# A change to a kernel

A Trainium2 kernel in raw Bass. Each change is traced through the code before it is run; then its result is given, and at the end why.

## The inputs

The reference program's inputs, by name, type and shape:

~~~text
L0_attn_x: float32 [8, 256, 256]
L0_attn_w_qkv: float32 [768, 256]
L0_attn_w_lr: float32 [6, 256]
L0_attn_w_o: float32 [256, 256]
L0_attn_w0: float32 [2, 128, 128]
L0_attn_w1: float32 [2, 128, 128]
L0_attn_w2: float32 [2, 128, 128]
L0_attn_o_norm_w: float32 [128]
L0_ffn_gate_w: float32 [16, 256]
L0_ffn_w13: float32 [16, 352, 256]
L0_ffn_w2: float32 [16, 256, 176]
L0_ffn_sw13: float32 [704, 256]
L0_ffn_sw2: float32 [256, 352]
L0_c: float32 [8, 256]
L0_wmod: float32 [256, 1536]
~~~

## The kernel

This version passes the check below. Parts that the changes do not touch are left out, as marked.

~~~python
import math
import struct
from contextlib import ExitStack
import concourse.bass as bass
from concourse import mybir
F32 = mybir.dt.float32
F32R = mybir.dt.float32r
BF16 = mybir.dt.bfloat16
ALU = mybir.AluOpType
ACT = mybir.ActivationFunctionType
AX = mybir.AxisListType
P = 128
B, L, D = 8, 256, 256
T = B * L
NT = T // P
TPB = L // P
BLK = 512
NBLK = T // BLK
KC = D // P
NH, HD = 2, 128
QKV = 3 * D
NLR = 3 * NH
NMAT = B * NH * 3
MPG = BLK // P
NGRP = NMAT // MPG
E, I, TOPK = 16, 176, 6
# ... lines 27 to 29 left out
CPG = 5
# ... lines 31 to 34 left out
LN_EPS = 1e-5
L2_EPS = 1e-5
BASE_LR = 0.01
BASE_LR_INV = BASE_LR + math.log(-math.expm1(-BASE_LR))
NS_COEFFS = [(4.0848, -6.8946, 2.927), (3.9505, -6.3029, 2.6377), (3.7418, -5.5913, 2.3037),
             (2.8769, -3.1427, 1.2046), (2.8366, -3.0525, 1.2012)]
NS_STEPS = len(NS_COEFFS)
SA, CA, GA, SB_, CB, GB = range(6)
# ... lines 43 to 47 left out
NS = [tuple(as_bf16(v) for v in abc) for abc in NS_COEFFS]
def build(nc, x_d, c_d, wmod_d, qkvw_d, w02_d, w1_d, wnat_d, wo_d, onw_d, gate_d, sel_d, ident_d, moew_d, out_d):
    ctx = ExitStack()
    with ctx:
# ... lines 52 to 61 left out
        def sb(name, shape, dt):
            n = 1
            for s in shape[1:]:
                n *= s
            return at(name, shape, dt, region(n * (2 if dt == BF16 else 4)))
        K16 = T * 2 * 4
# ... lines 68 to 71 left out
        R_qT = region(K16)
        R_kT = region(K16)
        R_vT = region(K16)
        R_dw = region(NMAT * P * 4)
        R_x1T = R_kT + NMAT * P * 4
        R_tmp = region(32768)
# ... lines 78 to 80 left out
        qk = at("qk", [P, 2 * NH, NT, P], F32, R_q)
        v = at("v", [P, NH, NT, P], F32, R_v)
        qT = at("qT", [P, NH, T], F32, R_qT)
        kT = at("kT", [P, NH, T], F32, R_kT)
        vT = at("vT", [P, NH, T], F32, R_vT)
        h1T = at("h1T", [P, KC, T], F32, R_dw)
        dw = at("dw", [P, NMAT, P], F32, R_dw)
        X = at("X", [P, NMAT, P], BF16, R_q)
        WT = at("WT", [P, NMAT, P], F32, R_kT)
        h2T = at("h2T", [P, KC, T], F32, R_qT)
        x1T = at("x1T", [P, KC, T], F32, R_x1T)
        h2hi = at("h2hi", [P, KC, T], F32R, R_x1T + K16)
        assert R_x1T + 2 * K16 == R_dw + NMAT * P * 4
        h2lo = at("h2lo", [P, KC, T], F32R, R_q)
        wog = at("wog", [P, B, NH, D], F32, R_wo)
        whi = [at("whi0", [P, CPG, WCOLS], F32R, R_k), at("whi1", [P, CPG, WCOLS], F32R, R_wo)]
        wlo = [at("wlo0", [P, CPG, WCOLS], F32R, R_v), at("wlo1", [P, CPG, WCOLS], F32R, R_x)]
        def carve(start, names):
            made, where = [], start
            for name, shape, dt in names:
                n = 2 if dt == BF16 else 4
                for s in shape[1:]:
                    n *= s
# ... lines 104 to 117 stand in the diff
        s_sb, hid, dhb, dgb, kl0, kl2, vl1 = ([tb[i], tb[7 + i]] for i in range(7))
        sg, u = tb[14], tb[15]
        (XT, Ar, Br), end = carve(R_tmp, [
            ("XT", [P, NMAT, P], BF16), ("Ar", [P, 2, BLK], BF16), ("Br", [P, 2, BLK], BF16)])
        assert end <= R_wo
        (g_sb, gh, osq, oT), end = carve(R_tmp, [
            ("g_sb", [P, 2, NH, L], F32), ("gh", [P, 2, NH, L], F32), ("osq", [P, 2, NH, L], F32), ("oT", [P, 2, NH, L], F32)])
        assert end <= R_tmp + 20480
        (ex, pe, top8, rep, msk, cmb, r1, r2, c3), end = carve(R_tmp, [
# ... lines 127 to 129 left out
        (sgm, am, pm, ahi, alo), end = carve(R_kT, [
            ("sgm", [P, 2, BLK], F32), ("am", [P, 2, BLK], F32), ("pm", [P, 3, BLK], F32)] + [
            ("ahi", [P, 3, BLK], F32R), ("alo", [P, 2, BLK], F32R)])
        assert end <= R_x1T
        (raw,), end = carve(R_tmp + 20480, [("raw", [P, 2, WCOLS], F32)])
        assert end <= R_wo
        ident = sb("ident", [P, P], F32)
        identb = sb("identb", [P, P], BF16)
        aI = sb("aI", [P, NS_STEPS, P], BF16)
# ... lines 139 to 145 left out
        scT = sb("scT", [P, KC, B], F32)
        modc = sb("modc", [P, 6, KC, B], F32)
        gab = sb("gab", [P, KC, B], F32)
        gsg = sb("gsg", [P, KC, B], F32)
        onw = sb("onw", [P, 1], F32)
# ... lines 151 to 161 stand in the diff
        lrs = sb("lrs", [P, NT, NLR], F32)
        lrq = sb("lrq", [P, NT, NLR], F32)
        lrp = sb("lrp", [P, NT, NLR], F32)
        lr = sb("lr", [P, NT, NLR], F32)
        fss = sb("fss", [P, NMAT], F32)
        fnb = sb("fnb", [P, NMAT], BF16)
        finv = sb("finv", [P, NMAT], F32)
# ... lines 169 to 175 stand in the diff
        oss = sb("oss", [P, NT * NH], F32)
        rr = sb("rr", [P, NT * NH], F32)
        mx = sb("mx", [P, NT], F32)
        sm = sb("sm", [P, NT], F32)
        junk = sb("junk", [P, P], F32)
        banks = [ctx.enter_context(nc.psum_tensor(f"ps{i}", [P, 2 * BLK], F32)) for i in range(4)]
# ... lines 182 to 191 stand in the diff
            "f_ps", "f_sd", "f_b", "f_inv", "x_init", "t_ps", "t_sb", "a_ps", "a_sb", "b_ps", "b_sb", "x_ps", "x_sb",
            "w_ok", "wt_ps", "wt_sb", "rss_ok", "ws_chain", "w_scale",
            "gh_ps", "g_ok", "gh_ok", "o_ps", "o_ok", "osq_ok", "oss_ps", "oss_v", "rr_ok", "y_ps", "x1a", "x1_ok",
            "x1t_ps", "x1t_ok", "stat2", "agg2", "var2", "rs2_ok", "xn2_ok", "tr2_ps", "h2_ok", "hi_ok", "lo_ok",
            "lg_ps", "rt", "rt_ex", "c3_ok", "c3_ps", "c3T_ok",
            "w_hi", "w_prep", "e_up", "e_sg", "e_a", "e_p", "e_hi", "e_lo", "e_dn", "y_acc")}
        block = ctx.enter_context(nc.Block())
        def bc(ap, n):
            return ap.to_broadcast(list(ap.shape[:-1]) + [n])
# ... lines 201 to 207 left out
            return bank(4 + i).rearrange("p (m d) -> p m d", d=P)
        def xt_ps(m):
            return bank(6 + m % 2).bitcast(BF16)[:, 0:BLK].rearrange("p (a d) -> p a d", d=P)
        def c3_ps(blk):
            return bank(4 + blk % 2).bitcast(BF16)[0:SPLITS * CROWS, 0:BLK]
# ... lines 213 to 220 stand in the diff
            sp.dma_start(sel[:, :, :], sel_d).then_inc(S["ld_sel"], 16)
            sp.wait_ge(S["dw_ps"], B)
            for j in range(CH):
                if j >= 2:
                    sp.wait_ge(S["w_prep"], j - 1)
                sp.dma_start(raw[:, j % 2, :], moew_d[:, j, :]).then_inc(S[f"ld_raw{j % 2}"], 16)
            for i in range(NBLK):
                sp.wait_ge(S["y_acc"], 2 * KC * ((NWG - 1) * NBLK + i + 1))
                sp.dma_start(out_d[:, :, i * BLK:(i + 1) * BLK], x1T[:, :, i * BLK:(i + 1) * BLK]).then_inc(S["st_out"], 16)
            sp.wait_ge(S["st_out"], 16 * NBLK)
        @block.gpsimd
        def _(po):
# ... lines 233 to 242 stand in the diff
                i, t = b % 2, b * TPB
                if b >= 2:
                    po.wait_ge(S["dw_ps"], b - 1)
                for h in range(NH):
                    for dst, j in ((kl0, 0), (kl2, 2)):
                        out = dst[i][:, :, :].rearrange("p (t h) d -> p t h d", h=NH)[:, :, h, :]
                        po.tensor_tensor(out, qk[:, NH + h, t:t + TPB, :], bc(lr[:, t:t + TPB, 3 * h + j:3 * h + j + 1], P),
                                         ALU.mult).then_inc(S["b_kl"], 1)
                po.wait_ge(S["b_u"], b + 1)
                po.tensor_tensor(u[:, :, :], s_sb[i][:, :, :], u[:, :, :], ALU.subtract).then_inc(S["b_ds"], 1)
            def split_weights(j):
                wg, c = divmod(j, CPG)
                if c == 0:
                    if wg == 0:
                        po.wait_ge(S["x_init"], NGRP)
                        po.wait_ge(S["dw_ps"], B)
                    elif wg == 1:
                        po.wait_ge(S["y_ps"], NT)
                        po.wait_ge(S["tr2_ps"], B)
                    else:
                        po.wait_ge(S["e_dn"], (wg - 1) * NBLK * CPG)
                po.wait_ge(S[f"ld_raw{j % 2}"], 16 * (j // 2 + 1))
                po.tensor_copy(whi[wg % 2][:, c, :], raw[:, j % 2, :]).then_inc(S["w_hi"], 1)
                po.wait_ge(S["w_hi"], j + 1)
                po.tensor_tensor(wlo[wg % 2][:, c, :], raw[:, j % 2, :], whi[wg % 2][:, c, :].bitcast(F32),
                                 ALU.subtract).then_inc(S["w_prep"], 1)
            for j in range(CPG):
                split_weights(j)
            for g in range(NGRP):
                po.wait_ge(S["x_sb"], NGRP * (NS_STEPS - 1) + g + 1)
                wv = dw[:, g * MPG:(g + 1) * MPG, :]
                po.tensor_tensor(wv, wv, X[:, g * MPG:(g + 1) * MPG, :], ALU.add).then_inc(S["w_ok"], 1)
# ... lines 275 to 289 stand in the diff
                b = s - 1
                if b >= 0:
                    po.wait_ge(S["oss_v"], b + 1)
                    po.tensor_tensor(rr[:, 4 * b:4 * b + 4], oss[:, 4 * b:4 * b + 4], mhalf[:, :], ALU.pow).then_inc(S["rr_ok"], 1)
                if s + 2 < B:
                    row_scales(s + 2)
                if b >= 0:
                    t = TPB * b
                    po.wait_ge(S["var2"], b + 1)
                    po.tensor_tensor(rstd[:, t:t + TPB], var2[:, t:t + TPB], mhalf[:, 0:TPB], ALU.pow).then_inc(S["rs2_ok"], 1)
            for j in range(CPG, CH):
# ... lines 301 to 345 stand in the diff
                    m = b * 6 + h * 3
                    if h == 0:
                        ac.wait_ge(S["dw_ps"], b + 1)
                    ac.activation(dw[:, m:m + 3, :], bank(6 + h)[:, 0:3 * P].rearrange("p (a d) -> p a d", d=P),
                                  ACT.Copy).then_inc(S["dw_sb"], 1)
            def grad_squares(b):
                ac.wait_ge(S["xb_ok"], b + 1)
                for m in range(b * 6, b * 6 + 6):
                    if m:
                        ac.wait_ge(S["f_ss"], m)
                    ac.activation(junk[:, :], X[:, m, :], ACT.Square, bias=zero[:, :], accum_out=fss[:, m:m + 1]).then_inc(S["f_ss"], 1)
            for b in range(B):
# ... lines 358 to 361 left out
                ac.activation(s_sb[i][:, :, :], gate_ps(i), ACT.Sigmoid, bias=zero[:, :]).then_inc(S["sig"], 1)
# ... lines 363 to 376 left out
            ac.activation(fnb[:, :], bank(0)[:, 0:NMAT], ACT.Sqrt, bias=zero[:, :]).then_inc(S["f_sd"], 1)
            for g in range(NGRP):
                ac.wait_ge(S["t_ps"], g + 1)
                ac.activation(XT[:, g * MPG:(g + 1) * MPG, :], xt_ps(g), ACT.Copy).then_inc(S["t_sb"], 1)
            for r in range(NGRP * NS_STEPS + 2):
                n = r
                if n < NGRP * NS_STEPS:
# ... lines 384 to 386 left out
                    ac.activation(Ar[:, n % 2, :], bank(n % 2), ACT.Copy, scale=NS[n // NGRP][1]).then_inc(S["a_sb"], 1)
                n = r - 2
                if n >= 0:
                    g = n % NGRP
                    ac.wait_ge(S["x_ps"], n + 1)
                    ac.activation(X[:, g * MPG:(g + 1) * MPG, :], bank(4 + n % 2).rearrange("p (a d) -> p a d", d=P),
                                  ACT.Copy).then_inc(S["x_sb"], 1)
            def row_squares(b):
                ac.wait_ge(S["w_ok"], (6 * b + 5) // MPG + 1)
                for m in range(6 * b, 6 * b + 6):
                    if m:
                        ac.wait_ge(S["rss_ok"], m)
                    ac.activation(junk[:, :], dw[:, m, :], ACT.Square, bias=zero[:, :], accum_out=rows[:, m:m + 1]).then_inc(S["rss_ok"], 1)
            row_squares(0)
            row_squares(1)
            for s in range(B + 3):
                b = s - 1
                if 0 <= b < B:
# ... lines 405 to 407 left out
                    ac.activation(osq[:, b % 2, :, :], oT[:, b % 2, :, :], ACT.Square, bias=zero[:, :]).then_inc(S["osq_ok"], 1)
                b = s
                if b < B:
                    ac.wait_ge(S["gh_ps"], b + 1)
                    ac.wait_ge(S["w_scale"], b + 1)
                    if b >= 2:
                        ac.wait_ge(S["gh_ok"], NH * (b - 1))
                    for h in range(NH):
                        ac.activation(g_sb[:, b % 2, h, :], bank(2)[:, h * L:(h + 1) * L], ACT.Silu,
                                      scale=wsc[:, b, 3 * h:3 * h + 1], bias=zero[:, :]).then_inc(S["g_ok"], 1)
                b = s - 3
                if b >= 0:
# ... lines 420 to 425 stand in the diff
                    ac.wait_ge(S["h2_ok"], KC * (b + 1))
                    ac.activation(h2hi[:, :, tok], h2T[:, :, tok], ACT.Copy).then_inc(S["hi_ok"], 1)
                for b in (2 * s + 2, 2 * s + 3):
                    if b < B:
                        row_squares(b)
                b = s - 2
                if 0 <= b < B:
                    ac.wait_ge(S["x1t_ps"], b + 1)
                    ac.wait_ge(S["rss_ok"], NMAT)
                    ac.activation(x1T[:, :, b * L:(b + 1) * L], bank(6).rearrange("p (c t) -> p c t", c=KC), ACT.Copy).then_inc(S["x1t_ok"], 1)
            ac.wait_ge(S["rt"], 2)
            ac.activation(ex[:, :, :], ex[:, :, :], ACT.Exp, bias=zero[:, :]).then_inc(S["rt_ex"], 1)
            for blk in range(NBLK):
                ac.wait_ge(S["c3_ps"], blk + 1)
                ac.activation(c3T[:, blk * BLK:(blk + 1) * BLK], c3_ps(blk), ACT.Copy).then_inc(S["c3T_ok"], 1)
            NU = NWG * NBLK * CPG
            def high(n):
# ... lines 443 to 445 left out
                ac.activation(ahi[:, n % 3, :], pm[:, n % 3, :], ACT.Copy).then_inc(S["e_hi"], 1)
            for n in range(NU):
# ... lines 448 to 450 left out
                ac.activation(sgm[:, n % 2, :], bank(n % 2), ACT.Silu, bias=zero[:, :]).then_inc(S["e_sg"], 1)
                if n >= 1:
                    high(n - 1)
            high(NU - 1)
# ... lines 455 to 515 stand in the diff
                pe_.wait_ge(S["b_dg"], b + 1)
                pe_.wait_ge(S["b_kl"], 4 * (b + 1))
                pe_.wait_ge(S["b_vl"], 4 * (b + 1))
                if b >= 1:
                    pe_.wait_ge(S["dw_sb"], NH * b)
                for h in range(NH):
                    for j, (left, right) in enumerate(((dgb, kl0), (vl1, hid), (dhb, kl2))):
                        for tl in range(TPB):
                            last = mm(bank(6 + h)[:, j * P:(j + 1) * P], left[i][:, tl * NH + h, :], right[i][:, tl * NH + h, :],
                                      start=(tl == 0), stop=(tl == TPB - 1))
                last.then_inc(S["dw_ps"], 1)
            for b in range(B):
                i = b % 2
                if b < 2:
                    pe_.wait_ge(S["at_sb_v"], NBLK * NH)
                    pe_.wait_ge(S["at_sb_a"], 2 * NBLK * NH)
# ... lines 532 to 544 left out
            mm(bank(0)[:, 0:NMAT], ones[:, :], fss[:, :], start=True, stop=True).then_inc(S["f_ps"], 1)
# ... lines 546 to 673 left out
            def down(n):
                wg, blk, c = n // (NBLK * CPG), n // CPG % NBLK, n % CPG
# ... lines 676 to 684 left out
            def up(n):
                wg, blk, c = n // (NBLK * CPG), n // CPG % NBLK, n % CPG
# ... lines 687 to 689 left out
                if wg == 0 and c == 0:
                    pe_.wait_ge(S["lo_ok"], BLK // L * (blk + 1))
# ... lines 692 to 700 left out
            def combine(n):
                wg, blk, c = n // (NBLK * CPG), n // CPG % NBLK, n % CPG
                mm(bank(4 + n % 2), sel[:, wg * CPG + c, :], c3T[:, blk * BLK:(blk + 1) * BLK], start=True, stop=True).then_inc(S["e_up"], 1)
# ... lines 704 to 706 left out
            for blk in range(NBLK):
                if blk >= 2:
                    pe_.wait_ge(S["c3T_ok"], blk - 1)
                for i in range(4):
                    last = pe_.transpose(c3_ps(blk)[:, i * P:(i + 1) * P], c3[:, blk * 4 + i, :], identb[:, :])
                last.then_inc(S["c3_ps"], 1)
            pe_.wait_ge(S["c3T_ok"], NBLK)
            pe_.wait_ge(S["ld_sel"], 16)
# ... lines 715 to 722 left out
        def _(ve):
            ve.memset(zero[:, :], 0.0).then_inc(S["const"], 1)
            ve.memset(eps[:, :], LN_EPS).then_inc(S["const"], 1)
            ve.memset(ones[:, :], 1.0).then_inc(S["const"], 1)
# ... lines 727 to 749 stand in the diff
                ve.wait_ge(done, base + 2)
# ... lines 751 to 797 stand in the diff
                nonlocal n_c
                n_c += 1
                ins.then_inc(S["lr_c"], 1)
                ve.wait_ge(S["lr_c"], n_c)
            step(ve.tensor_scalar(lrp[:, :, :], lra[:, :, :], 2.0, None, ALU.add))
            step(ve.reciprocal(lrp[:, :, :], lrp[:, :, :]))
            step(ve.tensor_tensor(lrs[:, :, :], lra[:, :, :], lrp[:, :, :], ALU.mult))
            step(ve.tensor_tensor(lrq[:, :, :], lrs[:, :, :], lrs[:, :, :], ALU.mult))
            step(ve.tensor_scalar(lrp[:, :, :], lrq[:, :, :], 1.0 / 15, None, ALU.mult))
            for k in (13, 11, 9, 7, 5, 3):
                step(ve.scalar_tensor_tensor(out=lrp[:, :, :], in0=lrp[:, :, :], scalar=1.0 / k, in1=lrq[:, :, :], op0=ALU.add, op1=ALU.mult))
# ... lines 809 to 818 stand in the diff
            for b in range(B):
                i = b % 2
                ve.wait_ge(S["sig"], b + 1)
                if b >= 2:
# ... lines 823 to 825 left out
                ve.tensor_tensor(sg[:, :, :], s_sb[i][:, :, :], gate_ps(i), ALU.mult).then_inc(S["b_sg"], 1)
                ve.wait_ge(S["b_sg"], b + 1)
                ve.scalar_tensor_tensor(out=u[:, :, :], in0=s_sb[i][:, :, :], scalar=-1.0, in1=sg[:, :, :], op0=ALU.add, op1=ALU.mult).then_inc(S["b_u"], 1)
                ve.tensor_tensor(hid[i][:, :, :], sg[:, :, :], hid_ps(i), ALU.mult).then_inc(S["b_hid"], 1)
                ve.tensor_tensor(dhb[i][:, :, :], sg[:, :, :], dh_ps(i), ALU.mult).then_inc(S["b_dhb"], 1)
                ve.wait_ge(S["b_ds"], b + 1)
                ve.tensor_tensor(dgb[i][:, :, :], u[:, :, :], hid_ps(i), ALU.mult).then_inc(S["b_t"], 1)
                ve.wait_ge(S["b_t"], b + 1)
                ve.tensor_tensor(dgb[i][:, :, :], dgb[i][:, :, :], dh_ps(i), ALU.mult).then_inc(S["b_dg"], 1)
# ... lines 835 to 838 left out
            ve.tensor_scalar(fnb[:, :], fnb[:, :], 1e-7, None, ALU.add).then_inc(S["f_b"], 1)
            ve.wait_ge(S["f_b"], 1)
            ve.reciprocal(finv[:, :], fnb[:, :]).then_inc(S["f_inv"], 1)
            ve.wait_ge(S["f_inv"], 1)
            for g in range(NGRP):
                Xg = X[:, g * MPG:(g + 1) * MPG, :]
                ve.tensor_tensor(Xg, Xg, bc(finv[:, g * MPG:(g + 1) * MPG].rearrange("p (a o) -> p a o", o=1), P), ALU.mult).then_inc(S["x_init"], 1)
            NR = NGRP * NS_STEPS
            for r in range(NR + 5):
                n = r - 1
                if 0 <= n < NR:
# ... lines 850 to 853 left out
                    ve.scalar_tensor_tensor(out=Br[:, n % 2, :], in0=bank(2 + n % 2), scalar=c_ / (b_ * b_), in1=Ar[:, n % 2, :],
                                            op0=ALU.mult, op1=ALU.add).then_inc(S["b_sb"], 1)
# ... lines 856 to 865 left out
            for s in range(B + 3):
                b = s - 1
                if 0 <= b < B:
# ... lines 869 to 871 left out
                    for h in range(NH):
                        ve.tensor_scalar(oT[:, b % 2, h, :], bank(4)[:, h * L:(h + 1) * L], wsc[:, b, 3 * h + 1:3 * h + 2],
                                         None, ALU.mult).then_inc(S["o_ok"], 1)
                b = s
                if b < B:
                    ve.wait_ge(S["w_scale"], b + 1)
                    if b >= 2:
                        ve.wait_ge(S["o_ps"], b - 1)
                    for h in range(NH):
                        ve.wait_ge(S["g_ok"], NH * b + h + 1)
                        ve.scalar_tensor_tensor(out=gh[:, b % 2, h, :], in0=bank(3)[:, h * L:(h + 1) * L], scalar=wsc[:, b, 3 * h + 2:3 * h + 3],
                                                in1=g_sb[:, b % 2, h, :], op0=ALU.mult, op1=ALU.mult).then_inc(S["gh_ok"], 1)
                b = s - 1
                if 0 <= b < B:
                    cols = slice(4 * b, 4 * b + 4)
                    ve.wait_ge(S["oss_ps"], b + 1)
                    ve.tensor_scalar(oss[:, cols], bank(7)[:, cols], 1.0 / HD, LN_EPS, ALU.mult, ALU.add).then_inc(S["oss_v"], 1)
                b = s - 2
                if 0 <= b < B:
                    ve.wait_ge(S["rs2_ok"], b + 1)
                    ve.wait_ge(S["x1t_ps"], b + 1)
                    for t in range(b * TPB, (b + 1) * TPB):
                        ve.tensor_scalar(x[:, t, :], x[:, t, :], mv[:, t, 0:1], rstd[:, t:t + 1], ALU.subtract, ALU.mult).then_inc(S["xn2_ok"], 1)
                b = s - 1
                if 0 <= b < B:
                    ve.wait_ge(S["rr_ok"], b + 1)
                    tiles = range(b * TPB, (b + 1) * TPB)
                    for h, done in enumerate(("x1a", "x1_ok")):
                        for t in tiles:
                            ve.wait_ge(S["y_ps"] if h == 0 else S["x1a"], t + 1)
                            ve.scalar_tensor_tensor(out=x[:, t, :], in0=bank(5 * (t % TPB))[:, h * D:(h + 1) * D], scalar=rr[:, t * NH + h:t * NH + h + 1],
                                                    in1=x[:, t, :], op0=ALU.mult, op1=ALU.add).then_inc(S[done], 1)
                    for t in tiles:
                        ve.wait_ge(S["x1_ok"], t + 1)
                        ve.bn_stats(st[:, t, :], x[:, t, :]).then_inc(S["stat2"], 1)
# ... lines 907 to 910 left out
                    ve.tensor_scalar(var2[:, b * TPB:(b + 1) * TPB], mv[:, b * TPB:(b + 1) * TPB, 1], LN_EPS, None, ALU.add).then_inc(S["var2"], 1)
# ... lines 912 to 959 left out
            def add_y(q):
                blk = q % NBLK
# ... lines 962 to 983 left out
def kernel(**inputs):
# ... lines 985 to 991 left out
    wnat = np.stack([m[h] for h in range(NH) for m in (w0, w1, w2)], 1)
# ... lines 993 to 1027 left out
~~~

## The check

Each version is built for the chip and then run in the instruction-level simulator with its race detector on. The run must end, and the outputs must be finite and agree with the reference within bounds. A version can fail by a data race, a semaphore race, a deadlock, NaN or inf, wrong values, a read of memory that it has not written, or a refusal by the build. The simulator fills memory that was never written with NaN and refuses most reads of bytes that still belong to an earlier tile.

## Change 1, to the kernel above

~~~diff
--- before.py
+++ after.py
@@ -104,14 +104,12 @@
                 made.append(at(name, shape, dt, where))
                 where += (n + 31) // 32 * 32
             return made, where
-        (wmod, xn, sq, ohot, garow, gaab, gasg), end = carve(R_tmp, [
+        (wmod, xn, sq, ohot, garow, gaab, gasg, woT, wnat), end = carve(R_tmp, [
             ("wmod", [P, KC, 6 * D], F32), ("xn", [P, 4, D], F32), ("sq", [P, 2, BLK], F32), ("ohot", [B, B, P], F32),
-            ("garow", [B, D], F32), ("gaab", [B, D], F32), ("gasg", [B, D], F32)])
+            ("garow", [B, D], F32), ("gaab", [B, D], F32), ("gasg", [B, D], F32), ("woT", [P, NH, D], F32), ("wnat", [P, 6, P], F32)])
         assert end <= R_wo
-        (qkvw,), end = carve(R_qT, [("qkvw", [P, KC, QKV + NLR], F32)])
-        assert end <= R_kT
-        (woT, wnat), end = carve(end, [("woT", [P, NH, D], F32), ("wnat", [P, 6, P], F32)])
-        assert end <= R_kT
+        (qkvw,), end = carve(R_dw + K16, [("qkvw", [P, KC, QKV + NLR], F32)])
+        assert end <= R_tmp
         names = [(f"{n}{i}", [P, 4, P], F32) for i in range(2) for n in ("s_", "hid", "dhb", "dgb", "kl0", "kl2", "vl1")]
         tb, end = carve(R_tmp, names + [("sg", [P, 4, P], F32), ("u", [P, 4, P], F32)])
         assert end <= R_wo
@@ -151,11 +149,13 @@
         eps = sb("eps", [P, 1], F32)
         zero = sb("zero", [P, 1], F32)
         wss = sb("wss", [P, 6], F32)
+        wnorm = sb("wnorm", [P, 6], F32)
         st = sb("st", [P, NT, 6], F32)
         mv = sb("mv", [P, NT, 2], F32)
         rstd = sb("rstd", [P, NT], F32)
         var2 = sb("var2", [P, NT], F32)
         ss = sb("ss", [P, 2 * NH, NT], F32)
+        qkn = sb("qkn", [P, 2 * NH, NT], F32)
         rn = sb("rn", [P, 2 * NH, NT], F32)
         lrz = sb("lrz", [P, NT, NLR], F32)
         lra = sb("lra", [P, NT, NLR], F32)
@@ -169,7 +169,7 @@
         rows = sb("rows", [P, NMAT], F32)
         rowsn = sb("rowsn", [P, NMAT], F32)
         rowsi = sb("rowsi", [P, NMAT], F32)
-        half = sb("half", [P, 6], F32)
+        half = sb("half", [P, 16], F32)
         mhalf = sb("mhalf", [P, 4], F32)
         mone = sb("mone", [P, 6], F32)
         wsc = sb("wsc", [P, B, 6], F32)
@@ -182,10 +182,10 @@
         def bank(i):
             return banks[i // 2][:, (i % 2) * BLK:(i % 2 + 1) * BLK]
         S = {n: sem(n) for n in (
-            "ld_x0", "ld_x1", "ld_mod", "ld_qkv", "ld_c", "ld_wn", "ld_w", "ld_sel", "ld_raw0", "ld_raw1", "st_out",
-            "const", "silu_c", "mod_ps", "mod_sb", "mod_ok", "ohot_ok", "ga_ps", "ga_sb", "ga_ok", "gb_ps", "gb_done", "wn_ss",
-            "stat1", "stat", "sd", "rs_ok", "xn_ok", "tr_ps", "h1_ok",
-            "qkv_ps", "qk_sb", "v_sb", "sq_ok", "ss_ok", "nrm", "nrm_ok", "sc_k", "sc_q", "at_ps", "at_sb_a", "at_sb_v",
+            "ld_xa", "ld_xb", "ld_xc", "ld_mod", "ld_mod2", "ld_id", "ld_qkv", "ld_c", "ld_wn", "ld_w", "ld_sel", "ld_raw0", "ld_raw1", "st_out",
+            "const", "silu_c", "mod_ps", "mod_sb", "mod_ok", "ohot_ok", "ga_ps", "ga_sb", "ga_ok", "wo_ok", "gb_ps", "gb_done", "wn_ss", "wn_ok",
+            "stat1", "agg1", "var1", "rs_ok", "xn_ok", "tr_ps", "h1_ok",
+            "qkv_ps", "qk_sb", "v_sb", "sq_ok", "ss_ok", "nrm", "nrm_e", "nrm_ok", "sc_k", "sc_q", "at_ps", "at_sb_a", "at_sb_v",
             "lr_z", "lr_e", "lr_c", "lr_ok",
             "up_ps", "sig", "b_sg", "b_u", "b_ds", "b_dhb", "b_hid", "b_t", "b_dg", "b_kl", "b_vl", "dw_ps", "dw_sb",
             "xb_ok", "f_ss",
@@ -213,8 +213,9 @@
         @block.sync
         def _(sp):
             sp.dma_start(cT[:, :, :], c_d).then_inc(S["ld_c"], 16)
-            sp.dma_start(wmod[:, :, :], wmod_d).then_inc(S["ld_mod"], 16)
-            sp.dma_start(x[:, NT // 2:, :], x_d[:, NT // 2:, :]).then_inc(S["ld_x1"], 16)
+            sp.dma_start(x[:, 0:4, :], x_d[:, 0:4, :]).then_inc(S["ld_xa"], 16)
+            sp.dma_start(x[:, 4:8, :], x_d[:, 4:8, :]).then_inc(S["ld_xb"], 16)
+            sp.dma_start(x[:, 8:, :], x_d[:, 8:, :]).then_inc(S["ld_xc"], 16)
             sp.dma_start(w02[:, :, :], w02_d).then_inc(S["ld_w"], 16)
             sp.dma_start(w1s[:, :, :], w1_d).then_inc(S["ld_w"], 16)
             sp.dma_start(gatew[:, :, :], gate_d).then_inc(S["ld_w"], 16)
@@ -233,10 +234,24 @@
             po.dma_start(wnat[:, :, :], wnat_d).then_inc(S["ld_wn"], 16)
             po.dma_start(woT[:, :, :], wo_d).then_inc(S["ld_wn"], 16)
             po.dma_start(onw[:, :], onw_d).then_inc(S["ld_wn"], 16)
-            po.wait_ge(S["nrm_ok"], 1)
-            for t in range(NT):
-                q_t = qk[:, 0:NH, t, :]
-                po.tensor_tensor(q_t, q_t, bc(rn[:, 0:NH, t:t + 1], P), ALU.mult).then_inc(S["sc_q"], 1)
+            po.wait_ge(S["const"], 6)
+            def inverse_deviation(blk):
+                po.wait_ge(S["var1"], blk + 1)
+                po.tensor_tensor(rstd[:, blk * 4:blk * 4 + 4], var2[:, blk * 4:blk * 4 + 4], mhalf[:, :], ALU.pow).then_inc(S["rs_ok"], 1)
+            for blk in range(NBLK - 1):
+                inverse_deviation(blk)
+            po.wait_ge(S["wn_ss"], 6)
+            po.tensor_tensor(wnorm[:, :], wss[:, :], half[:, 0:6], ALU.pow).then_inc(S["wn_ok"], 1)
+            for blk in range(NBLK):
+                tiles = slice(blk * 4, blk * 4 + 4)
+                po.wait_ge(S["ss_ok"], 4 * (blk + 1))
+                po.tensor_tensor(qkn[:, :, tiles], ss[:, :, tiles], half[:, :].rearrange("p (a t) -> p a t", a=2 * NH), ALU.pow).then_inc(S["nrm"], 1)
+                po.wait_ge(S["nrm_ok"], blk + 1)
+                for t in range(blk * 4, blk * 4 + 4):
+                    q_t = qk[:, 0:NH, t, :]
+                    po.tensor_tensor(q_t, q_t, bc(rn[:, 0:NH, t:t + 1], P), ALU.mult).then_inc(S["sc_q"], 1)
+                if blk == 0:
+                    inverse_deviation(NBLK - 1)
             po.wait_ge(S["lr_ok"], 1)
             po.wait_ge(S["sc_k"], NT)
             for b in range(B):
@@ -275,15 +290,14 @@
             def row_scales(b):
                 m = slice(6 * b, 6 * b + 6)
                 po.wait_ge(S["rss_ok"], 6 * (b + 1))
-                po.tensor_tensor(rowsn[:, m], rows[:, m], half[:, :], ALU.pow).then_inc(S["ws_chain"], 1)
+                po.tensor_tensor(rowsn[:, m], rows[:, m], half[:, 0:6], ALU.pow).then_inc(S["ws_chain"], 1)
                 po.wait_ge(S["ws_chain"], 3 * b + 1)
                 po.tensor_scalar(rowsi[:, m], rowsn[:, m], L2_EPS, None, ALU.add).then_inc(S["ws_chain"], 1)
                 po.wait_ge(S["ws_chain"], 3 * b + 2)
                 po.tensor_tensor(rowsn[:, m], rowsi[:, m], mone[:, :], ALU.pow).then_inc(S["ws_chain"], 1)
                 po.wait_ge(S["ws_chain"], 3 * b + 3)
-                po.tensor_tensor(wsc[:, b, :], rowsn[:, m], wss[:, :], ALU.mult).then_inc(S["w_scale"], 1)
-            po.wait_ge(S["const"], 6)
-            po.wait_ge(S["wn_ss"], 7)
+                po.tensor_tensor(wsc[:, b, :], rowsn[:, m], wnorm[:, :], ALU.mult).then_inc(S["w_scale"], 1)
+            po.wait_ge(S["wn_ok"], 1)
             row_scales(0)
             row_scales(1)
             for s in range(B + 1):
@@ -301,45 +315,50 @@
                 split_weights(j)
         @block.scalar
         def _(ac):
-            ac.dma_start(x[:, 0:NT // 2, :], x_d[:, 0:NT // 2, :]).then_inc(S["ld_x0"], 16)
-            ac.dma_start(ident[:, :], ident_d).then_inc(S["ld_qkv"], 16)
+            ac.dma_start(wmod[:, :, 0:2 * D], wmod_d[:, :, 0:2 * D]).then_inc(S["ld_mod"], 16)
+            ac.dma_start(ident[:, :], ident_d).then_inc(S["ld_id"], 16)
             ac.dma_start(qkvw[:, :, :], qkvw_d).then_inc(S["ld_qkv"], 16)
+            ac.dma_start(wmod[:, :, 2 * D:], wmod_d[:, :, 2 * D:]).then_inc(S["ld_mod2"], 16)
             ac.wait_ge(S["const"], 3)
             ac.wait_ge(S["ld_c"], 16)
             ac.activation(scT[:, :, :], cT[:, :, :], ACT.Silu, bias=zero[:, :]).then_inc(S["silu_c"], 1)
-            ac.wait_ge(S["ld_wn"], 48)
-            for m in range(6):
-                if m:
-                    ac.wait_ge(S["wn_ss"], m)
-                ac.activation(junk[:, :], wnat[:, m, :], ACT.Square, bias=zero[:, :], accum_out=wss[:, m:m + 1]).then_inc(S["wn_ss"], 1)
-            ac.wait_ge(S["wn_ss"], 6)
-            ac.activation(wss[:, :], wss[:, :], ACT.Sqrt, bias=zero[:, :]).then_inc(S["wn_ss"], 1)
-            ac.wait_ge(S["stat"], NT)
-            ac.activation(rstd[:, :], mv[:, :, 1], ACT.Sqrt, bias=eps[:, :]).then_inc(S["sd"], 1)
-            ac.wait_ge(S["mod_ok"], 1)
-            for n in range(NBLK * KC):
-                blk, c = divmod(n, KC)
+            def h1_out(blk, c):
+                n = blk * KC + c
                 ac.wait_ge(S["tr_ps"], n + 1)
                 for i in range(BLK // L):
                     b = blk * (BLK // L) + i
-                    ac.activation(h1T[:, c, b * L:(b + 1) * L], bank(n % 4)[:, i * L:(i + 1) * L], ACT.Identity,
+                    ac.activation(h1T[:, c, b * L:(b + 1) * L], bank(n % 2)[:, i * L:(i + 1) * L], ACT.Identity,
                                   scale=modc[:, CA, c, b:b + 1], bias=modc[:, SA, c, b:b + 1]).then_inc(S["h1_ok"], 1)
-            for t in range(NT):
-                ac.wait_ge(S["qkv_ps"], t + 1)
-                ac.activation(qk[:, :, t, :], bank(4 + t % 2).rearrange("p (a d) -> p a d", d=P), ACT.Silu,
-                              bias=zero[:, :]).then_inc(S["qk_sb"], 1)
-                ac.activation(v[:, :, t, :], bank(6 + t % 2)[:, 0:NH * HD].rearrange("p (a d) -> p a d", d=P), ACT.Silu,
-                              bias=zero[:, :]).then_inc(S["v_sb"], 1)
-                ac.activation(lrz[:, t, :], bank(6 + t % 2)[:, NH * HD:NH * HD + NLR], ACT.Copy).then_inc(S["v_sb"], 1)
-            ac.wait_ge(S["ss_ok"], NT)
-            ac.activation(rn[:, :, :], ss[:, :, :], ACT.Sqrt, bias=zero[:, :]).then_inc(S["nrm"], 1)
+            def turned_out(blk, kind):
+                for h in range(NH):
+                    n = blk * 6 + kind * NH + h
+                    ac.wait_ge(S["at_ps"], n + 1)
+                    dst = (vT, kT)[kind]
+                    ac.activation(dst[:, h, blk * BLK:(blk + 1) * BLK], bank(2 + n % 2), ACT.Copy).then_inc(S["at_sb_a"], 1)
+            ac.wait_ge(S["mod_ok"], 1)
+            for c in range(KC):
+                h1_out(0, c)
+            for t in range(NT + 5):
+                blk, i = divmod(t, 4)
+                if t < NT:
+                    ac.wait_ge(S["qkv_ps"], t + 1)
+                    ac.activation(qk[:, :, t, :], bank(4 + t % 2).rearrange("p (a d) -> p a d", d=P), ACT.Silu,
+                                  bias=zero[:, :]).then_inc(S["qk_sb"], 1)
+                    ac.activation(v[:, :, t, :], bank(6 + t % 2)[:, 0:NH * HD].rearrange("p (a d) -> p a d", d=P), ACT.Silu,
+                                  bias=zero[:, :]).then_inc(S["v_sb"], 1)
+                    ac.activation(lrz[:, t, :], bank(6 + t % 2)[:, NH * HD:NH * HD + NLR], ACT.Copy).then_inc(S["v_sb"], 1)
+                if i in (1, 2) and blk + 1 < NBLK:
+                    h1_out(blk + 1, i - 1)
+                if i in (2, 3) and blk >= 1:
+                    turned_out(blk - 1, i - 2)
+                if t == 3:
+                    ac.wait_ge(S["ld_wn"], 48)
+                    for m in range(6):
+                        if m:
+                            ac.wait_ge(S["wn_ss"], m)
+                        ac.activation(junk[:, :], wnat[:, m, :], ACT.Square, bias=zero[:, :], accum_out=wss[:, m:m + 1]).then_inc(S["wn_ss"], 1)
             ac.wait_ge(S["lr_z"], 2)
             ac.activation(lra[:, :, :], lra[:, :, :], ACT.Exp, scale=-1.0, bias=zero[:, :]).then_inc(S["lr_e"], 1)
-            for n in range(2 * NBLK * NH):
-                kind, blk, h = n // (NBLK * NH), n // NH % NBLK, n % NH
-                ac.wait_ge(S["at_ps"], n + 1)
-                dst = vT if kind == 0 else kT
-                ac.activation(dst[:, h, blk * BLK:(blk + 1) * BLK], bank(n % 4), ACT.Copy).then_inc(S["at_sb_a"], 1)
             ac.wait_ge(S["lr_ok"], 1)
             def grads_out(b):
                 for h in range(NH):
@@ -420,6 +439,7 @@
                     tok = slice(b * L, (b + 1) * L)
                     ac.wait_ge(S["tr2_ps"], b + 1)
                     ac.wait_ge(S["wt_ps"], NGRP)
+                    ac.wait_ge(S["mod_sb"], 8)
                     for c in range(KC):
                         ac.activation(h2T[:, c, tok], bank(1)[:, c * L:(c + 1) * L], ACT.Identity,
                                       scale=modc[:, CB, c, b:b + 1], bias=modc[:, SB_, c, b:b + 1]).then_inc(S["h2_ok"], 1)
@@ -455,61 +475,82 @@
         @block.tensor
         def _(pe_):
             mm = pe_.matmul
-            pe_.wait_ge(S["silu_c"], 1)
-            pe_.wait_ge(S["ld_mod"], 16)
-            for j in range(6):
-                for c in range(KC):
-                    for kc in range(KC):
-                        last = mm(bank(4)[:, (j * KC + c) * B:(j * KC + c + 1) * B],
-                                  wmod[:, kc, j * D + c * P:j * D + (c + 1) * P], scT[:, kc, :], start=(kc == 0), stop=(kc == KC - 1))
-            last.then_inc(S["mod_ps"], 1)
-            for kc in range(KC):
-                last = mm(bank(5)[0:B, 0:D], scT[:, kc, :], wmod[:, kc, GA * D:(GA + 1) * D], start=(kc == 0), stop=(kc == KC - 1))
-            last.then_inc(S["ga_ps"], 1)
-            pe_.wait_ge(S["ld_qkv"], 32)
-            for n in range(NBLK * KC):
-                blk, c = divmod(n, KC)
+            def modulation(js):
+                for j in js:
+                    for c in range(KC):
+                        for kc in range(KC):
+                            last = mm(bank(3)[:, (j * KC + c) * B:(j * KC + c + 1) * B],
+                                      wmod[:, kc, j * D + c * P:j * D + (c + 1) * P], scT[:, kc, :], start=(kc == 0), stop=(kc == KC - 1))
+                last.then_inc(S["mod_ps"], 1)
+            def xn_turned(blk, c):
+                n = blk * KC + c
                 pe_.wait_ge(S["xn_ok"], 4 * (blk + 1))
-                if n >= 4:
-                    pe_.wait_ge(S["h1_ok"], 2 * (n - 3))
+                if n >= 2:
+                    pe_.wait_ge(S["h1_ok"], 2 * (n - 1))
                 for i in range(4):
-                    last = pe_.transpose(bank(n % 4)[:, i * P:(i + 1) * P], xn[:, i, c * P:(c + 1) * P], ident[:, :])
+                    last = pe_.transpose(bank(n % 2)[:, i * P:(i + 1) * P], xn[:, i, c * P:(c + 1) * P], ident[:, :])
                 last.then_inc(S["tr_ps"], 1)
-            pe_.wait_ge(S["ga_ok"], 4)
-            pe_.wait_ge(S["ohot_ok"], 1)
-            for b in range(B):
+            def gate_spread(b):
+                pe_.wait_ge(S["ga_ok"], 4)
+                pe_.wait_ge(S["ohot_ok"], 1)
                 if b < 2:
-                    pe_.wait_ge(S["mod_sb"], 1)
+                    pe_.wait_ge(S["mod_sb"], 3)
                 else:
                     pe_.wait_ge(S["gb_done"], b - 1)
-                mm(bank(4 + b % 2)[:, 0:D], ohot[:, b, :], garow[:, :], start=True, stop=True).then_inc(S["gb_ps"], 1)
-            for t in range(NT):
-                if t < 2:
-                    pe_.wait_ge(S["gb_done"], B)
-                else:
-                    pe_.wait_ge(S["v_sb"], 2 * (t - 1))
-                pe_.wait_ge(S["h1_ok"], 4 * (t // 4 + 1))
-                for o, n0, n1 in ((bank(4 + t % 2), 0, BLK), (bank(6 + t % 2), BLK, QKV + NLR)):
-                    for c in range(KC):
-                        last = mm(o[:, 0:n1 - n0], h1T[:, c, t * P:(t + 1) * P], qkvw[:, c, n0:n1], start=(c == 0), stop=(c == KC - 1))
-                last.then_inc(S["qkv_ps"], 1)
-            for n in range(3 * NBLK * NH):
-                kind, blk, h = n // (NBLK * NH), n // NH % NBLK, n % NH
+                mm(bank(2 + b % 2)[:, 0:D], ohot[:, b, :], garow[:, :], start=True, stop=True).then_inc(S["gb_ps"], 1)
+            def turned(blk, kind):
                 if kind == 0:
                     pe_.wait_ge(S["v_sb"], 2 * 4 * (blk + 1))
                 else:
                     pe_.wait_ge(S["sc_k"] if kind == 1 else S["sc_q"], 4 * (blk + 1))
-                if n < 4:
-                    pe_.wait_ge(S["h1_ok"], 2 * NBLK * KC)
-                elif n - 4 < 2 * NBLK * NH:
-                    pe_.wait_ge(S["at_sb_a"], n - 3)
-                else:
-                    pe_.wait_ge(S["at_sb_v"], n - 3 - 2 * NBLK * NH)
-                for i in range(4):
-                    t = blk * 4 + i
-                    src = v[:, h, t, :] if kind == 0 else qk[:, (NH if kind == 1 else 0) + h, t, :]
-                    last = pe_.transpose(bank(n % 4)[:, i * P:(i + 1) * P], src, ident[:, :])
-                last.then_inc(S["at_ps"], 1)
+                for h in range(NH):
+                    n = blk * 6 + kind * NH + h
+                    if kind == 0 and blk == 0:
+                        pe_.wait_ge(S["gb_done"], B)
+                    elif kind == 0:
+                        pe_.wait_ge(S["at_sb_v"], NH * (blk - 1) + h + 1)
+                    else:
+                        pe_.wait_ge(S["at_sb_a"], 2 * NH * blk + NH * (kind - 1) + h + 1)
+                    for i in range(4):
+                        t = blk * 4 + i
+                        src = v[:, h, t, :] if kind == 0 else qk[:, (NH if kind == 1 else 0) + h, t, :]
+                        last = pe_.transpose(bank(2 + n % 2)[:, i * P:(i + 1) * P], src, ident[:, :])
+                    last.then_inc(S["at_ps"], 1)
+            pe_.wait_ge(S["silu_c"], 1)
+            pe_.wait_ge(S["ld_mod"], 16)
+            modulation((SA, CA))
+            pe_.wait_ge(S["ld_id"], 16)
+            for c in range(KC):
+                xn_turned(0, c)
+            pe_.wait_ge(S["ld_qkv"], 16)
+            for t in range(NT + 5):
+                blk, i = divmod(t, 4)
+                if t < NT:
+                    if t >= 2:
+                        pe_.wait_ge(S["v_sb"], 2 * (t - 1))
+                    pe_.wait_ge(S["h1_ok"], 4 * (blk + 1))
+                    for o, n0, n1 in ((bank(4 + t % 2), 0, BLK), (bank(6 + t % 2), BLK, QKV + NLR)):
+                        for c in range(KC):
+                            last = mm(o[:, 0:n1 - n0], h1T[:, c, t * P:(t + 1) * P], qkvw[:, c, n0:n1], start=(c == 0), stop=(c == KC - 1))
+                    last.then_inc(S["qkv_ps"], 1)
+                if t == 0:
+                    pe_.wait_ge(S["ld_mod2"], 16)
+                    pe_.wait_ge(S["mod_sb"], 1)
+                    modulation((SB_, CB, GB))
+                    for kc in range(KC):
+                        last = mm(bank(2)[0:B, 0:D], scT[:, kc, :], wmod[:, kc, GA * D:(GA + 1) * D], start=(kc == 0), stop=(kc == KC - 1))
+                    last.then_inc(S["ga_ps"], 1)
+                if 2 <= t < 6:
+                    gate_spread(2 * (t - 2))
+                    gate_spread(2 * (t - 2) + 1)
+                if i in (1, 2) and blk + 1 < NBLK:
+                    xn_turned(blk + 1, i - 1)
+                if i in (2, 3) and blk >= 1:
+                    turned(blk - 1, i - 2)
+                if i == 0 and blk >= 2:
+                    turned(blk - 2, 2)
+            turned(NBLK - 1, 1)
+            turned(NBLK - 1, 2)
             pe_.wait_ge(S["ld_w"], 48)
             def grads(b):
                 i = b % 2
@@ -727,23 +768,20 @@
             ve.memset(half[:, :], 0.5).then_inc(S["const"], 1)
             ve.memset(mhalf[:, :], -0.5).then_inc(S["const"], 1)
             ve.memset(mone[:, :], -1.0).then_inc(S["const"], 1)
-            ve.wait_ge(S["ld_qkv"], 32)
-            ve.tensor_copy(identb[:, :], ident[:, :]).then_inc(S["const"], 1)
-            for k in range(NS_STEPS):
-                ve.tensor_scalar(aI[:, k, :], ident[:, :], NS[k][0], None, ALU.mult).then_inc(S["const"], 1)
-            ve.tensor_copy(ohot[:, :, :], bc(ident[0:B, 0:B].rearrange("p (b o) -> p b o", o=1), P)).then_inc(S["ohot_ok"], 1)
-            for t in range(NT):
-                if t % 8 == 0:
-                    ve.wait_ge(S["ld_x0" if t == 0 else "ld_x1"], 16)
-                ve.bn_stats(st[:, t, :], x[:, t, :]).then_inc(S["stat1"], 1)
-            for t in range(NT):
-                ve.wait_ge(S["stat1"], t + 1)
-                ve.bn_aggr(mv[:, t, :], st[:, t, :]).then_inc(S["stat"], 1)
-            ve.wait_ge(S["mod_ps"], 1)
-            ve.tensor_copy(modc[:, :, :, :], bank(4)[:, 0:6 * KC * B].rearrange("p (j c b) -> p j c b", j=6, c=KC)).then_inc(S["mod_sb"], 1)
-            ve.wait_ge(S["mod_sb"], 1)
-            for j in (CA, CB):
-                ve.tensor_scalar(modc[:, j, :, :], modc[:, j, :, :], 1.0, None, ALU.add).then_inc(S["mod_sb"], 1)
+            def stats(blk):
+                for t in range(blk * 4, blk * 4 + 4):
+                    ve.bn_stats(st[:, t, :], x[:, t, :]).then_inc(S["stat1"], 1)
+                for t in range(blk * 4, blk * 4 + 4):
+                    ve.wait_ge(S["stat1"], t + 1)
+                    ve.bn_aggr(mv[:, t, :], st[:, t, :]).then_inc(S["agg1"], 1)
+                ve.wait_ge(S["agg1"], 4 * (blk + 1))
+                ve.tensor_scalar(var2[:, blk * 4:blk * 4 + 4], mv[:, blk * 4:blk * 4 + 4, 1], LN_EPS, None, ALU.add).then_inc(S["var1"], 1)
+            def normalise(blk):
+                ve.wait_ge(S["rs_ok"], blk + 1)
+                if blk >= 1:
+                    ve.wait_ge(S["tr_ps"], KC * blk)
+                for t in range(blk * 4, blk * 4 + 4):
+                    ve.tensor_scalar(xn[:, t % 4, :], x[:, t, :], mv[:, t, 0:1], rstd[:, t:t + 1], ALU.subtract, ALU.mult).then_inc(S["xn_ok"], 1)
             def gate_of(dst, src, mag, sign, done, base):
                 ve.scalar_tensor_tensor(out=mag, in0=src, scalar=-1.0, in1=src, op0=ALU.mult, op1=ALU.max).then_inc(done, 1)
                 ve.tensor_scalar(sign, src, 0.0, 2.0, ALU.is_ge, ALU.mult).then_inc(done, 1)
@@ -751,47 +789,84 @@
                 ve.tensor_scalar(mag, mag, 0.25, None, ALU.max).then_inc(done, 1)
                 ve.wait_ge(done, base + 3)
                 ve.scalar_tensor_tensor(out=dst, in0=sign, scalar=-1.0, in1=mag, op0=ALU.add, op1=ALU.mult).then_inc(done, 1)
-            gate_of(modc[:, GB, :, :], modc[:, GB, :, :], gab[:, :, :], gsg[:, :, :], S["mod_sb"], 3)
-            ve.wait_ge(S["mod_sb"], 7)
-            ve.tensor_copy(gab[:, :, :], modc[:, GB, :, :]).then_inc(S["mod_ok"], 1)
-            ve.wait_ge(S["sd"], 1)
-            ve.reciprocal(rstd[:, :], rstd[:, :]).then_inc(S["rs_ok"], 1)
-            ve.wait_ge(S["rs_ok"], 1)
-            for t in range(NT):
-                if t >= 4:
-                    ve.wait_ge(S["tr_ps"], KC * (t // 4))
-                ve.tensor_scalar(xn[:, t % 4, :], x[:, t, :], mv[:, t, 0:1], rstd[:, t:t + 1], ALU.subtract, ALU.mult).then_inc(S["xn_ok"], 1)
-            ve.wait_ge(S["ga_ps"], 1)
-            ve.tensor_copy(garow[:, :], bank(5)[0:B, 0:D]).then_inc(S["ga_sb"], 1)
-            ve.wait_ge(S["ga_sb"], 1)
-            gate_of(garow[:, :], garow[:, :], gaab[:, :], gasg[:, :], S["ga_ok"], 0)
-            ve.wait_ge(S["ld_wn"], 48)
-            ve.tensor_scalar(woT[:, :, :], woT[:, :, :], onw[:, 0:1], None, ALU.mult).then_inc(S["ga_sb"], 1)
-            ve.wait_ge(S["ga_sb"], 2)
-            for b in range(B):
+            def gate_rows(b):
                 ve.wait_ge(S["gb_ps"], b + 1)
                 for h in range(NH):
-                    last = ve.tensor_tensor(wog[:, b, h, :], bank(4 + b % 2)[:, 0:D], woT[:, h, :], ALU.mult)
+                    last = ve.tensor_tensor(wog[:, b, h, :], bank(2 + b % 2)[:, 0:D], woT[:, h, :], ALU.mult)
                 last.then_inc(S["gb_done"], 1)
+            def q_out(blk):
+                for h in range(NH):
+                    n = blk * 6 + 2 * NH + h
+                    ve.wait_ge(S["at_ps"], n + 1)
+                    ve.tensor_copy(qT[:, h, blk * BLK:(blk + 1) * BLK], bank(2 + n % 2)).then_inc(S["at_sb_v"], 1)
+            def scale_k(blk):
+                tiles = slice(blk * 4, blk * 4 + 4)
+                ve.wait_ge(S["nrm"], blk + 1)
+                ve.tensor_scalar(qkn[:, :, tiles], qkn[:, :, tiles], L2_EPS, None, ALU.add).then_inc(S["nrm_e"], 1)
+                ve.wait_ge(S["nrm_e"], blk + 1)
+                ve.reciprocal(rn[:, :, tiles], qkn[:, :, tiles]).then_inc(S["nrm_ok"], 1)
+                ve.wait_ge(S["nrm_ok"], blk + 1)
+                for t in range(blk * 4, blk * 4 + 4):
+                    k_t = qk[:, NH:2 * NH, t, :]
+                    ve.tensor_tensor(k_t, k_t, bc(rn[:, NH:2 * NH, t:t + 1], P), ALU.mult).then_inc(S["sc_k"], 1)
+            ve.wait_ge(S["ld_xa"], 16)
+            stats(0)
+            ve.wait_ge(S["mod_ps"], 1)
+            psum_mod = bank(3)[:, 0:6 * KC * B].rearrange("p (j c b) -> p j c b", j=6, c=KC)
+            ve.tensor_copy(modc[:, SA:CA + 1, :, :], psum_mod[:, SA:CA + 1, :, :]).then_inc(S["mod_sb"], 1)
+            ve.wait_ge(S["mod_sb"], 1)
+            ve.tensor_scalar(modc[:, CA, :, :], modc[:, CA, :, :], 1.0, None, ALU.add).then_inc(S["mod_ok"], 1)
+            normalise(0)
+            ve.wait_ge(S["ld_xb"], 16)
+            stats(1)
+            normalise(1)
+            ve.wait_ge(S["ld_xc"], 16)
+            stats(2)
             for t in range(NT):
+                blk, i = divmod(t, 4)
                 ve.wait_ge(S["qk_sb"], t + 1)
                 if t >= 2:
                     ve.wait_ge(S["ss_ok"], t - 1)
                 ve.tensor_tensor(sq[:, t % 2, :].rearrange("p (a d) -> p a d", d=P), qk[:, :, t, :], qk[:, :, t, :], ALU.mult).then_inc(S["sq_ok"], 1)
                 ve.wait_ge(S["sq_ok"], t + 1)
                 ve.tensor_reduce(ss[:, :, t], sq[:, t % 2, :].rearrange("p (a d) -> p a d", d=P), AX.X, ALU.add).then_inc(S["ss_ok"], 1)
+                if t == 0:
+                    ve.wait_ge(S["ld_id"], 16)
+                    ve.tensor_copy(ohot[:, :, :], bc(ident[0:B, 0:B].rearrange("p (b o) -> p b o", o=1), P)).then_inc(S["ohot_ok"], 1)
+                    ve.wait_ge(S["mod_ps"], 2)
+                    ve.tensor_copy(modc[:, SB_:GB + 1, :, :], psum_mod[:, SB_:GB + 1, :, :]).then_inc(S["mod_sb"], 1)
+                    ve.wait_ge(S["ga_ps"], 1)
+                    ve.tensor_copy(garow[:, :], bank(2)[0:B, 0:D]).then_inc(S["ga_sb"], 1)
+                    ve.wait_ge(S["mod_sb"], 2)
+                    ve.tensor_scalar(modc[:, CB, :, :], modc[:, CB, :, :], 1.0, None, ALU.add).then_inc(S["mod_sb"], 1)
+                    gate_of(modc[:, GB, :, :], modc[:, GB, :, :], gab[:, :, :], gsg[:, :, :], S["mod_sb"], 3)
+                    ve.wait_ge(S["ga_sb"], 1)
+                    gate_of(garow[:, :], garow[:, :], gaab[:, :], gasg[:, :], S["ga_ok"], 0)
+                if t == 1:
+                    ve.wait_ge(S["ld_wn"], 48)
+                    ve.tensor_scalar(woT[:, :, :], woT[:, :, :], onw[:, 0:1], None, ALU.mult).then_inc(S["wo_ok"], 1)
+                    ve.wait_ge(S["wo_ok"], 1)
+                if 2 <= t < 6:
+                    gate_rows(2 * (t - 2))
+                    gate_rows(2 * (t - 2) + 1)
+                if t == 6:
+                    stats(3)
+                if i == 3 and 1 <= blk + 1 < NBLK - 1:
+                    normalise(blk + 2)
+                if i == 0 and blk >= 1:
+                    scale_k(blk - 1)
+                if i == 0 and blk >= 2:
+                    q_out(blk - 2)
+                if t == 9:
+                    ve.tensor_copy(identb[:, :], ident[:, :]).then_inc(S["const"], 1)
+                    for k in range(NS_STEPS):
+                        ve.tensor_scalar(aI[:, k, :], ident[:, :], NS[k][0], None, ALU.mult).then_inc(S["const"], 1)
             ve.wait_ge(S["v_sb"], 2 * NT)
             ve.tensor_scalar(lrz[:, :, :], lrz[:, :, :], BASE_LR_INV, None, ALU.add).then_inc(S["lr_z"], 1)
             ve.wait_ge(S["lr_z"], 1)
             ve.scalar_tensor_tensor(out=lra[:, :, :], in0=lrz[:, :, :], scalar=-1.0, in1=lrz[:, :, :], op0=ALU.mult, op1=ALU.max).then_inc(S["lr_z"], 1)
-            ve.wait_ge(S["nrm"], 1)
-            ve.tensor_scalar(rn[:, :, :], rn[:, :, :], L2_EPS, None, ALU.add).then_inc(S["nrm"], 1)
-            ve.wait_ge(S["nrm"], 2)
-            ve.reciprocal(rn[:, :, :], rn[:, :, :]).then_inc(S["nrm_ok"], 1)
-            ve.wait_ge(S["nrm_ok"], 1)
-            for t in range(NT):
-                k_t = qk[:, NH:2 * NH, t, :]
-                ve.tensor_tensor(k_t, k_t, bc(rn[:, NH:2 * NH, t:t + 1], P), ALU.mult).then_inc(S["sc_k"], 1)
+            scale_k(NBLK - 1)
+            q_out(NBLK - 2)
             ve.wait_ge(S["lr_e"], 1)
             n_c = 0
             def step(ins):
@@ -809,10 +884,7 @@
             step(ve.scalar_tensor_tensor(out=lrp[:, :, :], in0=lrp[:, :, :], scalar=1.0, in1=lrs[:, :, :], op0=ALU.add, op1=ALU.mult))
             step(ve.tensor_scalar(lrz[:, :, :], lrz[:, :, :], 0.0, None, ALU.max))
             ve.scalar_tensor_tensor(out=lr[:, :, :], in0=lrp[:, :, :], scalar=2.0, in1=lrz[:, :, :], op0=ALU.mult, op1=ALU.add).then_inc(S["lr_ok"], 1)
-            for n in range(NBLK * NH):
-                blk, h = divmod(n, NH)
-                ve.wait_ge(S["at_ps"], 2 * NBLK * NH + n + 1)
-                ve.tensor_copy(qT[:, h, blk * BLK:(blk + 1) * BLK], bank(n % 4)).then_inc(S["at_sb_v"], 1)
+            q_out(NBLK - 1)
             def cast_grads(b):
                 ve.wait_ge(S["dw_sb"], NH * (b + 1))
                 ve.tensor_copy(X[:, b * 6:b * 6 + 6, :], dw[:, b * 6:b * 6 + 6, :]).then_inc(S["xb_ok"], 1)
~~~

### Trace

1. Hunks in diff order.
 - Carve: `woT`, `wnat` go to the end of the `R_tmp` carve; `qkvw` goes to `R_dw + K16`.
 - Buffers: new `wnorm`, `qkn`; `half` widens to 16 columns.
 - Semaphores: renamed; new `ld_xa/xb/xc`, `ld_mod2`, `ld_id`, `wo_ok`, `wn_ok`, `agg1`, `var1`, `nrm_e`.
 - sync: x loads split in three; wmod leaves this queue.
 - gpsimd: pow now makes rstd, `wnorm` and `qkn`; q scaling goes per block.
 - row_scales: uses `half[:, 0:6]` and `wnorm`.
 - scalar: wmod loaded in two parts; h1, qkv and turned copies interleave.
 - scalar, h2 stage: `ac.wait_ge(S["mod_sb"], 8)` added.
 - tensor: modulation split, banks 0-1 for xn, 2-3 for gates and turned tiles, 4-7 for qkv.
 - vector: stats, normalise, gates, k scaling and q copies per block; the copy of `modc` GB into `gab` is gone.

2. Space. B=8, T=2048, NT=16, NBLK=4, KC=2, NMAT=48. The `R_tmp` carve is wmod 12288, xn 4096, sq 4096, ohot 4096, three rows of 1024, woT 2048, wnat 3072: total 32768, which equals `region(32768)`. `assert end <= R_wo` holds if R_wo follows (that line is left out). `qkvw`: 2*774*4 = 6192 at offset 16384 gives 22576, under 24576 of R_dw, and h1T occupies only the first 16384. No refusal there.

3. Do the later `tb` tiles overwrite live data? `sg` at offset 28672 covers the end of woT and the start of wnat; `u` at 30720 covers the rest of wnat. woT is read by DVE in gate_rows, and DVE waits for its own later `lr_z` increment before it writes `sg`; wnat is read by ACT at t=3, and `sg` waits on `S["sig"]` from a much later ACT instruction. `kl0`/`kl2` on Pool fall on wmod, ohot, garow and gaab, after `po.wait_ge(S["lr_ok"], 1)`, which DVE raises after its waits on `ga_ps` and all `gb_ps`. Ordered.

4. First trips. DVE: stats(0) raises var1 to 1; Pool has `const` >= 6 from the memsets zero, eps, ones, half, mhalf, mone, and raises rs_ok. PE modulation((SA, CA)) raises mod_ps to 1; DVE copies `modc` 0:2, mod_sb = 1, then the CA add raises mod_ok. normalise(0) gives xn_ok 4, PE turns block 0 into banks 0 and 1, ACT h1_out gives h1_ok 4, and PE t=0 may run. Could normalise(1) overwrite xn too early? `ve.wait_ge(S["tr_ps"], KC * blk)` = 2 covers both transposes.

5. PE t=0, second part: it waits mod_sb 1 before writing bank 3 again, so the DVE read of bank 3 has completed. GA goes to bank 2. DVE t=0 waits mod_ps 2 and ga_ps 1, copies both. gate_spread waits ga_ok 4 and mod_sb 3 before writing banks 2 and 3. Those reads have ended. b=2..7 wait `gb_done` b-1, which frees the bank of b-2.

6. Could the interleave lock up? PE t=1 and 2 turn block 1 (xn_ok 8, done before the DVE loop). Normalise(2) at DVE t=3 needs tr_ps 4, given by PE t=2. DVE gate_rows at t=2 needs gb_ps from PE t=2, which needs only DVE t=0. Pool blk 0 waits wn_ss 6 (ACT t=3), ss_ok 4, then nrm_ok 1 from scale_k(0) at DVE t=4, then rs_ok 4 needs stats(3) at t=6; normalise(3) at t=7 gets it. No cycle in this part.

7. Turned tiles: n = 6*blk + 2*kind + h, so bank 2 + h. Kind 0 of block 0 waits gb_done 8 (PE t=6, DVE finishes at t=5). Middle: blk=1, kind 0, h=0 waits at_sb_v 1, given by q_out(0) at DVE t=8; kind 1 waits at_sb_a 4+0+1 = 5; kind 2 waits 7. Last: turned(3,2) waits at_sb_a 15 and 16; totals are 16 and at_sb_v 8, as the later `at_sb_a, 2 * NBLK * NH` expects. Each bank is drained before its refill.

8. xn banks: n waits h1_ok 2*(n-1). For n=2 that is 2, the two ACT reads of bank 0 for n=0; for n=7 it is 12. Correct.

9. The new wait in the h2 stage: is mod_sb ever 8? Increments with the printed lines: copy of SA:CA+1 gives 1; the CA add now raises `mod_ok`, not mod_sb; copy of SB_:GB+1 gives 2; the CB add gives 3. Then `gate_of(..., S["mod_sb"], 3)`.
 - It raises `done` at mag (4) and at sign (5).
 - It waits base+2 = 5, raises at the 0.25 max (6), waits base+3 = 6, raises at the final scalar_tensor_tensor (7).

 The end is 7. The old code reached the same number (1 + 2 adds + 4) and waited 7; `ga_ok` 4 with base 0 also confirms four increments per gate_of. Hunk lines 727-749, line 750 and hunk from 751 print the whole of gate_of, so no increment hides inside it.

10. Could another instruction supply the eighth? The removed `tensor_copy(gab, ...)` raised mod_ok, not mod_sb, and nothing printed after gate_of names mod_sb. The left-out lines are unchanged; in the old version this semaphore was complete at 7 before the rest, and no printed line there raises it. So ACT, at s=3 with b=0, blocks on 8 for ever. h2_ok then stays 0, `lo_ok`, for which PE's `up` waits, is never raised, and y_acc never reaches what sync waits for before the stores.

11. Other places. The loss of the `gab` copy matters if the left-out add_y reads `gab`; the lines are left out. `wnorm` is written by Pool before row_scales, closed by `po.wait_ge(S["wn_ok"], 1)`. `qkn` passes Pool to DVE by nrm, rn back by nrm_ok; both counts are per block.

12. Weighing: the early banks and the `R_tmp` and `R_dw` overlaps checked here show ordering, and the one certain fault on every schedule is the wait for 8 on a semaphore that ends at 7. The forecast is a hang in the output stage on ACT.

Verdict before the run: it deadlocks (chance of passing: 4 in 100).

### Result

The version failed with a data race.

~~~text
PsumBankConflict: PSUM bank conflict (core 0): DVE READ(ps1) and the earlier PE WRITE(ps1) both use PSUM bank 2, partitions 0-31, and nothing orders them: the earlier instruction is PE instruction #234 and engine DVE is only synchronized with PE instructions through #218.
Prior Instruction I-2414 :  PE Matmult out=[dt.float32@ps1_set+384:[[1024, 128], [1, 128]]] in=[dt.float32@ident_116_set:[[128, 128], [1, 128]], dt.float32@qk_50_set+1920:[[8192, 128], [1, 128]]] start_tensor_calc=True stop_tensor_calc=True is_transpose=True tile_size=(128, 128) tile_position=(0, 0)  update:S[at_ps]++1
Current Instruction I-7157 : DVE TensorCopy wait:S[at_ps]>=23 out=[dt.float32@qT_52_set+1536:[[4096, 128], [1, 512]]] in=[dt.float32@ps1_set:[[1024, 128], [1, 512]]]  update:S[at_sb_v]++1
  Fi
~~~

## Trying a fix

DVE's read of bank 2 waits `at_ps` >= 23, so it is `q_out(3)`, h=0. The PE write's `qk` offset 1920 is 15 * 128: q, head 0, tile 15, the last transpose of `turned(3, 2)`, h=0. The PE loop's `range(NT + 5)` already calls `turned(3, 0)`, `turned(3, 1)`, `turned(3, 2)` at t=18, 19, 20. The added `turned(NBLK - 1, 1)` and `turned(NBLK - 1, 2)` repeat two calls: four transposes per head take #218 to #234, increment 27. Their waits on `at_sb_a` already hold, so nothing orders the refill after `q_out`. The repeats must go; ACT's loop has none. Separately, `mod_sb` ends at 7 against the new wait for 8 (step 9). The removed `gab` copy, counted on `mod_sb`, supplies the eighth.

~~~diff
--- before.py
+++ after.py
@@ -550,6 +550,4 @@
                 if i == 0 and blk >= 2:
                     turned(blk - 2, 2)
-            turned(NBLK - 1, 1)
-            turned(NBLK - 1, 2)
             pe_.wait_ge(S["ld_w"], 48)
             def grads(b):
@@ -843,4 +841,6 @@
                     ve.wait_ge(S["ga_sb"], 1)
                     gate_of(garow[:, :], garow[:, :], gaab[:, :], gasg[:, :], S["ga_ok"], 0)
+                    ve.wait_ge(S["mod_sb"], 7)
+                    ve.tensor_copy(gab[:, :, :], modc[:, GB, :, :]).then_inc(S["mod_sb"], 1)
                 if t == 1:
                     ve.wait_ge(S["ld_wn"], 48)
~~~

With the repeats gone, `at_ps` ends at 24 and each turned tile has one reader. `mod_sb` reaches 8, so ACT's h2 stage can start, and `gab` again holds the signed gate, which the left-out `add_y` likely reads. DVE's new wait for 7 needs only its own `gate_of` increments, so it adds no cycle. The remaining risk is another ordering fault in the left-out lines or the reused regions, hidden so far by the first stop. Chance of passing: 84 in 100.

The patched version passed the check.

The passing run agrees with removing the repeats and shows that ACT's wait for 8 is met; it does not prove either hunk alone, nor was a chip used. The patch cures both faults and keeps the interleave. That `add_y` reads `gab` was a guess; lowering ACT's wait to 7, without the copy, would also meet the count, but any left-out reader of `gab` would then find the magnitude and not the signed gate. "needs only its own `gate_of` increments": these give four of the seven; DVE's two `modc` copies and the CB add give the rest.

## Why change 1 failed

A counted wait orders a bank's refill only after the work that the increments it names show complete. The kind 2 call waits for ACT's copies of the k tiles, not for DVE's q copy from the same bank. Before the change one flat loop over n made each turned tile once, with a wait for the copy four tiles back. The rule on one bank and quadrant comes from the message, and the Trainium skill's PSUM page agrees: a chip reports a collision and readers mostly get wrong data. A chip run, not made, could be harmed; a late copy might also read k tiles as q. The second rule: a wait above a semaphore's total never ends.

The trace in hindsight. Step 7 went wrong: "Last: turned(3,2) waits at_sb_a 15 and 16 ... Each bank is drained before its refill." It took `turned(3, 2)` to happen once and never placed it in the loop. Running `divmod(t, 4)` for t=18 to 20 shows all three kinds of block 3 issued there. Counting `at_ps` would have shown 28 increments against the 24 indexes n = 0 to 23. The repeated kind 1 finds its waits (`at_sb_a` 13, 14) met, and no wait of a repeat names `at_sb_v` 7.

The count in steps 9 and 10 stands on the printed lines, provided that no left-out line raises `mod_sb`: it ends at 7 while ACT waits for 8, and the patched version supplies the eighth with the `gab` copy. The hang it predicts (not run) lies later, at the h2 stage, so step 12 named a real fault but missed the one met earlier: its finding that the checked banks show ordering is false for bank 2.

To carry over. When a loop is lengthened to drain a software pipeline and calls for the last block also follow it, run the last trips by hand and compare each completion semaphore's total with the total that the distinct work items should give. A semaphore wait indexed by item does not by itself protect a bank from a repeated item.
